# A change to a kernel

A Trainium2 kernel in Tile. Each change is traced through the code before it is run; then its result is given, and at the end why.

## The kernel

This version passes the check below.

~~~python
from contextlib import ExitStack
import concourse.bass as bass
import concourse.tile as tile
from concourse import mybir
from concourse.bass import ds, ts
from concourse._compat import with_exitstack
F32 = mybir.dt.float32
AF = mybir.ActivationFunctionType
ALU = mybir.AluOpType
PSUM = bass.MemoryType.PSUM
DRAM = bass.MemoryType.DRAM
P = 128
H = 512
TB = 2 * H
TP = TB // P
OFF = 4
EPS = 1e-5
PP0 = -1e38
class InOrder:
    def __init__(self, tc, engine):
        self.tc, self.engine = tc, engine
    def __getattr__(self, op):
        issue = getattr(self.engine, op)
        def ordered(*args, **kwargs):
            return self.tc.keep_in_program_order(issue(*args, **kwargs))
        return ordered
@with_exitstack
def tile_rwkv_attn_hadamard_ffn(
    ctx: ExitStack,
    tc: tile.TileContext,
    x: bass.AP,
    xT: bass.AP,
    vecs: bass.AP,
    wrkv: bass.AP,
    wpart: bass.AP,
    w2: bass.AP,
    wo: bass.AP,
    had: bass.AP,
    eye: bass.AP,
    outT: bass.AP,
    n_batch: int,
):
    nc = tc.nc
    NT, C = x.shape
    F = 2 * w2.shape[1] * P
    NB = C // P
    KH = NB // 2
    NF = F // P
    NR = (NF + NB) // 2
    QR = NR // 2
    n_blocks = NT // TB
    per_batch = n_blocks // n_batch
    pe, dve, act, pool, sp = (InOrder(tc, e) for e in (nc.tensor, nc.vector, nc.scalar, nc.gpsimd, nc.sync))
    const = ctx.enter_context(tc.tile_pool(name="const", bufs=1))
    ring_a = ctx.enter_context(tc.tile_pool(name="ring_a", bufs=3))
    small = ctx.enter_context(tc.tile_pool(name="small", bufs=2))
    ps = ctx.enter_context(tc.tile_pool(name="ps", bufs=1, space=PSUM))
    dram = ctx.enter_context(tc.tile_pool(name="dram", bufs=1, space=DRAM))
    part_w = dram.tile([3 * KH + NF, P, 7, KH, P], F32, name="part_w")
    down_w = dram.tile([2, 7, KH, P, QR, P], F32, name="down_w")
    deep_w = dram.tile([5, 7, P, QR, P], F32, name="deep_w")
    stat_d = dram.tile([n_blocks, 2, TB], F32, name="stat_d")
    right = const.tile([P, 2, NR, TB], F32, name="right")
    xnT = const.tile([P, NB, OFF + TB], F32, name="xnT")
    tf = const.tile([P, 4, KH, H], F32, name="tf")
    k_sb, v_sb = (const.tile([P, NB, TB], F32, name=n) for n in ("k_sb", "v_sb"))
    pieces_w = const.tile([P, 8, QR, P], F32, name="pieces_w")
    sa, sb = (const.tile([P, OFF + TB], F32, name=n) for n in ("sa", "sb"))
    e1b, e1 = (const.tile([P, TB], F32, name=n) for n in ("e1b", "e1"))
    banks = [ps.tile([P, H], F32, name=f"bank{b}") for b in range(8)]
    turn = [0]
    NP = NF // 2
    def unit(j):
        return right[:, j // NP, j % NP, :]
    def r_of(h):
        return right[:, h // KH, NP + h % KH, :]
    def row_of(kind, h):
        return r_of(h) if kind == 0 else (k_sb, v_sb)[kind - 1][:, h, :]
    def half_ring(n, *shape):
        flat = pieces_w[:, 4 * (n % 2) : 4 * (n % 2) + 4].rearrange("p u q c -> p (u q c)")
        size = 1
        for d in shape:
            size *= d
        names = [f"d{a}" for a in range(len(shape))]
        return flat[:, 0:size].rearrange(f"p ({' '.join(names)}) -> p {' '.join(names)}", **dict(zip(names, shape)))
    def bank():
        turn[0] += 1
        return banks[(turn[0] - 1) % 8]
    x_tok = k_sb.rearrange("p b t -> p (b t)").rearrange("p (t c) -> p t c", c=C)
    spread = v_sb[:, 0:2, :]
    stage = [v_sb[:, 2 + s // 2, ts(s % 2, H)] for s in range(4)]
    u2_of = [e1b[:, ts(g, H)] for g in range(KH)]
    x22_of = [e1[:, ts(g, H)] for g in range(KH)]
    mix_of = {1: tf.rearrange("p f k t -> p (f k t)").rearrange("p (b t) -> p b t", t=TB)}
    mix_of[2], mix_of[0] = right[:, 0, 0:NB, :], right[:, 0, NB : 2 * NB, :]
    t4_of = {kind: unit(NP + n) for n, kind in enumerate((1, 2, 0))}
    vec = const.tile([P, 5, NB], F32, name="vec")
    omm = const.tile([P, 3, NB], F32, name="omm")
    weff = const.tile([P, NB], F32, name="weff")
    had_sb, eye_sb, ones = (const.tile([P, P], F32, name=n) for n in ("had_sb", "eye_sb", "ones"))
    neg_half = const.tile([P, TP], F32, name="neg_half")
    carry = const.tile([P, NB, 3], F32, name="carry")
    def load_tokens(i):
        sp.dma_start(out=x_tok, in_=x[ds(i * TB, TB), :].rearrange("(p t) c -> p t c", p=P))
    def load_channels(i, t0=0, n=TB):
        dst = xnT[:, :, OFF + t0 : OFF + t0 + n]
        sp.dma_start(out=dst, in_=xT[:, ds(i * TB + t0, n)].rearrange("(b p) t -> p b t", p=P))
    def token_statistics(key, tok):
        m = tok.shape[1]
        st = small.tile([P, TP, nc.vector.BN_STATS_DIM], F32, tag="st", name=f"st_{key}")
        mv = small.tile([P, TP, nc.vector.BN_AGGR_DIM], F32, tag="mv", name=f"mv_{key}")
        rs = small.tile([P, 2, TP], F32, tag="rs", name=f"rs_{key}")
        for t in range(m):
            dve.bn_stats(out=st[:, t, :], in_=tok[:, t, :])
        for t in range(m):
            dve.bn_aggr(out=mv[:, t, :], in_=st[:, t, :])
        dve.tensor_scalar(rs[:, 0, 0:m], mv[:, 0:m, 1], EPS, None, ALU.add)
        pool.tensor_tensor(rs[:, 0, 0:m], rs[:, 0, 0:m], neg_half[:, 0:m], ALU.pow)
        dve.scalar_tensor_tensor(rs[:, 1, 0:m], mv[:, 0:m, 0], -1.0, rs[:, 0, 0:m], ALU.mult, ALU.mult)
        return rs
    def statistics(i):
        rs = token_statistics(i, x_tok)
        sp.dma_start(out=stat_d[i].rearrange("s (p t) -> p s t", p=P), in_=rs)
        sp.dma_start(out=spread, in_=stat_d[i].unsqueeze(0).to_broadcast([P, 2, TB]))
    def token_before(i):
        if i % per_batch == 0:
            dve.memset(xnT[:, :, OFF - 1 : OFF], 0.0)
        else:
            dve.tensor_copy(xnT[:, :, OFF - 1 : OFF], xnT[:, :, OFF + TB - 1 : OFF + TB])
    def normalize():
        for b in range(NB):
            for s, op in ((0, ALU.mult), (1, ALU.add)):
                xb = xnT[:, b, OFF : OFF + TB]
                dve.tensor_tensor(xb, xb, spread[:, s, :], op)
                yield
    HT = H // P
    def load_first_tokens(t, m):
        src = x[ds(t * P, m * P), :].rearrange("(t p) c -> p t c", p=P)
        sp.dma_start(out=x_tok[:, t : t + m, :], in_=src)
    def first_statistics(half):
        return token_statistics(f"f{half}", x_tok[:, half * HT : (half + 1) * HT, :])
    def first_diagonals(half, rs):
        diag = v_sb[:, half, :].rearrange("p (s t q) -> p s t q", s=2, q=P)
        for t in range(HT):
            dve.tensor_scalar(diag[:, 0, t], eye_sb, rs[:, 0, t : t + 1], None, ALU.mult)
            act.activation(diag[:, 1, t], eye_sb, AF.Copy, scale=rs[:, 1, t : t + 1])
        return diag
    def first_spread(diag):
        pts = []
        for s in range(2):
            pts.append(bank())
            pe.matmul(pts[s], lhsT=ones, rhs=diag[:, s].rearrange("p t q -> p (t q)"), start=True, stop=True)
        return pts
    def first_normalized(half, pts):
        for b in range(NB + 1):
            if b < NB:
                xb = xnT[:, b, OFF + half * H : OFF + (half + 1) * H]
                dve.tensor_tensor(xb, xb, pts[0], ALU.mult)
                dve.tensor_tensor(xb, xb, pts[1], ALU.add)
                mix_before(1, b, half * H, H)
            if b:
                mix_here(1, b - 1, half * H, H)
    def mix_before(kind, b, t0=0, n=TB):
        m, before = mix_of[kind][:, b, t0 : t0 + n], xnT[:, b, OFF - 1 + t0 : OFF - 1 + t0 + n]
        act.activation(m, before, AF.Copy, scale=omm[:, kind, b : b + 1])
    def mix_here(kind, b, t0=0, n=TB):
        m, here = mix_of[kind][:, b, t0 : t0 + n], xnT[:, b, OFF + t0 : OFF + t0 + n]
        dve.scalar_tensor_tensor(m, here, vec[:, kind, b : b + 1], m, ALU.mult, ALU.add)
    def mixed_block(kind, b):
        mix_before(kind, b)
        mix_here(kind, b)
    def mixed(kind):
        for b in range(NB):
            mixed_block(kind, b)
    def load_square(i, kind):
        t = half_ring({1: 0, 2: 1, 0: 0}[kind], NB, C)
        sp.dma_start(out=t, in_=wrkv[kind])
        return t
    def projected(kind, w, h, half):
        pt = bank()
        for b in range(NB):
            pe.matmul(
                pt, lhsT=w[:, b, ts(h, P)], rhs=mix_of[kind][:, b, ts(half, H)], start=(b == 0), stop=(b == NB - 1)
            )
        dst = row_of(kind, h)[:, ts(half, H)]
        if kind == 0:
            act.activation(dst, pt, AF.Tanh, scale=0.5)
        else:
            act.copy(dst, pt)
    def wkv(h):
        w_h, u_h = weff[:, h : h + 1], vec[:, 4, h : h + 1]
        r, k, v = (row_of(kind, h) for kind in range(3))
        a0, a1, b0, b1 = sa[:, OFF - 1 : OFF - 1 + TB], sa[:, OFF : OFF + TB], sb[:, OFF - 1 : OFF - 1 + TB], sb[:, OFF : OFF + TB]
        first_a, first_b, last_a, last_b = a0[:, 0:1], b0[:, 0:1], a1[:, TB - 1 : TB], b1[:, TB - 1 : TB]
        tt, stt, scan, copy = dve.tensor_tensor, dve.scalar_tensor_tensor, dve.tensor_tensor_scan, dve.tensor_copy
        cy = [carry[:, h, n : n + 1] for n in range(3)]
        def exp(t):
            act.activation(t, t, AF.Exp)
        copy(first_a, cy[0])
        scan(a1, w_h.to_broadcast([P, TB]), k, first_a, ALU.add, ALU.max)
        tt(b1, k, a1, ALU.subtract)
        yield
        stt(e1b, a0, w_h, a1, ALU.add, ALU.subtract)
        stt(e1, k, u_h, a0, ALU.add, ALU.max)
        stt(k, k, u_h, e1, ALU.add, ALU.subtract)
        tt(e1, a0, e1, ALU.subtract)
        copy(cy[0], last_a)
        yield
        exp(b1)
        exp(e1b)
        yield
        copy(first_a, cy[1])
        tt(a1, b1, v, ALU.mult)
        scan(a1, e1b, a1, first_a, ALU.mult, ALU.add)
        copy(cy[1], last_a)
        yield
        exp(k)
        exp(e1)
        yield
        copy(first_b, cy[2])
        scan(b1, e1b, b1, first_b, ALU.mult, ALU.add)
        copy(cy[2], last_b)
        tt(v, k, v, ALU.mult)
        yield
        num, den = e1, e1b
        tt(den, e1, b0, ALU.mult)
        tt(den, den, k, ALU.add)
        dve.reciprocal(den[:, 0:H], den[:, 0:H])
        yield
        dve.reciprocal(den[:, H:TB], den[:, H:TB])
        yield
        tt(num, e1, a0, ALU.mult)
        tt(num, num, v, ALU.add)
        stt(r, r, 1.0, num, ALU.add, ALU.mult)
        stt(r, r, 0.5, den, ALU.mult, ALU.mult)
        yield
    def quarters(m, first):
        return [m[:, kh * KH : (kh + 1) * KH, first + t * H : first + (t + 1) * H] for kh in range(2) for t in range(2)]
    def by_tile(t):
        return t.rearrange("p (k t) -> p k t", t=H)
    b11, b12, b21, b22 = quarters(xnT, OFF)
    t1, t2, t3, t4 = (tf[:, n] for n in range(4))
    def token_forms():
        sub = ALU.subtract
        pool.tensor_tensor(t1, b12, b11, sub)
        pool.tensor_tensor(t2, b22, t1, sub)
        pool.tensor_tensor(t3, b22, b12, sub)
        pool.tensor_tensor(t4, b21, t2, sub)
    def mix_forms(kind):
        m11, m12, m21, m22 = quarters(mix_of[kind], 0)
        if kind == 1:
            f1, f2 = (by_tile(s[:, OFF : OFF + TB]) for s in (sa, sb))
        else:
            slot = half_ring({2: 1, 0: 0}[kind], 2, KH, H)
            f1, f2 = slot[:, 0], slot[:, 1]
        f4 = by_tile(t4_of[kind])
        right_of[kind] = (m11, m21, m22, f1, f2, m12, f4)
        for out, x, y in ((f1, m12, m11), (f2, m22, f1), (m12, m22, m12), (f4, m21, f2)):
            dve.tensor_tensor(out, x, y, ALU.subtract)
            yield
    right_of = {"up": (b11, b21, b22, t1, t2, t3, t4)}
    def seven(key, w, right, tail, on11, on22, on12):
        m11, m21, m22, f1, f2, f3, f4 = right
        def product(pt, form, right, start):
            for b in range(KH):
                pe.matmul(
                    pt, lhsT=w[:, form, b, :], rhs=right[:, b, :], start=start and b == 0, stop=b == KH - 1,
                    skip_group_check=True,
                )
        s5 = small.tile([P, H], F32, tag="s5", name=f"s5_{key}")
        pa, pf, pb, pc, pd = (bank() for _ in range(5))
        product(pa, 0, m11, True)
        act.copy(pb, pa)
        product(pf, 4, f1, True)
        act.copy(s5, pf)
        product(pb, 5, f2, False)
        act.copy(pc, pb)
        for f in tail:
            f()
        product(pa, 1, m21, False)
        on11(pa)
        product(pb, 3, f3, False)
        act.copy(pd, pb)
        on22(pa, pb, s5)
        product(pc, 6, m22, False)
        on12(pc, s5)
        product(pd, 2, f4, False)
        return pb, pc, pd
    def seven_forms(t, a11, a12, a22, a21):
        sub = ALU.subtract
        pool.tensor_tensor(t[1], a21, a22, ALU.add)
        pool.tensor_tensor(t[2], t[1], a11, sub)
        pool.tensor_tensor(t[3], a12, t[2], sub)
        pool.tensor_tensor(t[0], a11, a21, sub)
    def forms_in(t):
        seven_forms([t[:, n] for n in range(3, 7)], *(t[:, n] for n in range(4)))
    def load_parts(i, n):
        t = ring_a.tile([P, 7, KH, P], F32, tag="a", name=f"part_{i}_{n}")
        if is_first(i, n):
            sp.dma_start(out=t[:, 0:4], in_=wpart[n])
            forms_in(t)
        else:
            sp.dma_start(out=t, in_=part_w[n])
        return t
    def is_first(i, n):
        return i == (1 if n < 3 * KH else 0)
    def keep_parts(i, n, t):
        if is_first(i, n):
            sp.dma_start(out=part_w[n], in_=t)
    def projected_pair(i, n, w, tail, hook):
        keep_parts(i, n, w)
        kind, g = (1, 2, 0)[n // KH], n % KH
        d11, d12, d21, d22 = (row_of(kind, mh * KH + g)[:, ts(t, H)] for mh in range(2) for t in range(2))
        def out(d, p):
            if kind == 0:
                act.activation(d, p, AF.Tanh, scale=0.5)
            else:
                act.copy(d, p)
        def on11(pa):
            out(d11, pa)
            hook()
        def on22(pa, pb, s5):
            dve.tensor_tensor(d22, pb, s5, ALU.add)
            hook()
        def on12(pc, s5):
            dve.tensor_tensor(d12, pc, s5, ALU.add)
            hook()
        pb, pc, pd = seven(f"{i}_r{n}", w, right_of[kind], tail, on11, on22, on12)
        left = [lambda: out(d21, pd)]
        if kind == 0:
            left += [lambda: out(d22, d22), lambda: out(d12, d12)]
        return left
    def up(i, j, w, tail, step):
        keep_parts(i, 3 * KH + j, w)
        h0, h1 = unit(j)[:, 0:H], unit(j)[:, H:TB]
        def on11(pa):
            act.activation(h0, pa, AF.Tanh, scale=0.5)
        def on22(pa, pb, s5):
            dve.scalar_tensor_tensor(h0, h0, 1.0, pa, ALU.add, ALU.mult)
            step()
            dve.tensor_tensor(pb, pb, s5, ALU.add)
        def on12(pc, s5):
            dve.tensor_tensor(pc, pc, s5, ALU.add)
            step()
        pb, pc, pd = seven(f"{i}_{j}", w, right_of["up"], tail, on11, on22, on12)
        return (
            lambda: act.activation(h1, pc, AF.Tanh, scale=0.5),
            lambda: dve.tensor_tensor(h0, h0, pd, ALU.mult),
            lambda: dve.scalar_tensor_tensor(h1, h1, 1.0, pc, ALU.add, ALU.mult),
            lambda: dve.tensor_tensor(h1, h1, pb, ALU.mult),
        )
    fold = [unit(NP + n) for n in range(NP)]
    def fold_load(n, m):
        for a in range(n, m):
            sp.dma_start(out=fold[a].rearrange("p (k c) -> p k c", c=C), in_=w2[:, a])
    def fold_products(n, m):
        left = []
        for part in (fold[a][:, ts(k, C)] for a in range(n, m) for k in range(2)):
            pt = bank()
            pe.matmul(pt, lhsT=had_sb, rhs=part, start=True, stop=True)
            left.append((part, pt))
        return left
    def fold_evict(left):
        for part, pt in left:
            act.mul(part, pt, 0.5 / float(F) ** 0.5)
    def fold_butterflies():
        at, spare = list(fold), e1
        s = 1
        while s < NP:
            for a in range(NP):
                if a & s:
                    continue
                xa, xb = at[a], at[a | s]
                dve.tensor_tensor(spare, xa, xb, ALU.subtract)
                dve.tensor_tensor(xa, xa, xb, ALU.add)
                at[a | s], spare = spare, xb
            s *= 2
        for a in range(NP):
            x0, x1 = at[a][:, 0:C], at[a][:, C : 2 * C]
            dve.tensor_tensor(spare[:, 0:C], x0, x1, ALU.add)
            dve.tensor_tensor(spare[:, C : 2 * C], x0, x1, ALU.subtract)
            at[a], spare = spare, at[a]
        return sorted(enumerate(at), key=lambda p: p[1] is not e1)
    def down_parts(n):
        t = half_ring(n, 7, KH, P)
        if n >= NP:
            sp.dma_start(out=t[:, 0:4], in_=wo[n - NP])
        return t
    def down_forms(j, at, t):
        n, a = at[j] if j < NP else (j, None)
        def keep(form, src):
            far = down_w[n // QR, form : form + src.shape[1], :, :, n % QR, :]
            sp.dma_start(out=far.rearrange("f g p c -> p (f g) c"), in_=src.rearrange("p f g c -> p (f g) c"))
        if n < NP:
            a = a.rearrange("p (k m g c) -> p k m g c", k=2, m=2, c=P)
            seven_forms([t[:, f] for f in range(4)], a[:, 0, 0], a[:, 1, 0], a[:, 1, 1], a[:, 0, 1])
            for form, src in ((0, a[:, 0, 0:1]), (1, a[:, 1]), (3, t[:, 0:4])):
                keep(form, src)
        else:
            forms_in(t)
            keep(0, t)
    PARTS = ((0, 0), (1, 0), (1, 1), (0, 1))
    DEEP = (1, 4, 6, 5, 2)
    def deep_forms(m):
        t = pieces_w[:, 0:7]
        for n, (rh, g) in enumerate(PARTS):
            sp.dma_start(out=t[:, n], in_=down_w[rh, DEEP[m], g])
        forms_in(t)
        return t
    def keep_deep(m, t):
        sp.dma_start(out=deep_w[m].rearrange("f p q c -> p f q c"), in_=t)
    def plain(form):
        return [("plain", form, PARTS[n]) for n in (0, 1, 3, 2)]
    def deep(m, *which):
        return [("deep", m, n) for n in which]
    order = (0, 1, 4, 6, 5, 3, 2)
    whole_program = [p for form in order for p in plain(form)]
    p1 = plain(0)
    program = [p1[0], p1[1], *deep(0, 0, 1), p1[2], *deep(0, 2), p1[3], *deep(0, 3, 4, 5), *deep(1, 0), *deep(0, 6)]
    for m, n in ((1, 1), (2, 0), (1, 2), (2, 1), (1, 3), (1, 4), (2, 2), (1, 5), (2, 3), (2, 4), (2, 5), (1, 6), (2, 6)):
        program += deep(m, n)
    for m, n in ((3, 0), (3, 1), (4, 0), (3, 2), (4, 1), (3, 3), (3, 4), (4, 2), (3, 5), (4, 3), (4, 4), (3, 6), (4, 5)):
        program += deep(m, n)
    p7 = plain(3)
    program += [p7[0], *deep(4, 6), *p7[1:]]
    DEEP_AT = (0, 4, 5, 6, 1, 3, 2)
    def piece(i, u):
        return pieces_w[:, (u + 4 - len(program if i else whole_program)) % 8]
    def load_piece(i, u):
        pieces = program if i else whole_program
        if u < len(pieces):
            kind, form, n = pieces[u]
            src = down_w[n[0], form, n[1]] if kind == "plain" else deep_w[form, DEEP_AT[n]]
            sp.dma_start(out=piece(i, u), in_=src)
    whole, lo, hi = slice(0, H), slice(0, H // 2), slice(H // 2, H)
    x11, x12, x22 = stage[0:2], stage[2:4], x22_of
    x21 = x11
    def quarter(kh, half, rh, cols):
        return right[:, kh, rh * QR : (rh + 1) * QR, ds(half * H + cols.start, cols.stop - cols.start)]
    def parts_of(kh, half):
        return [quarter(kh, half, rh, cols) for rh in range(2) for cols in (lo, hi)]
    def difference(out, x0, x1):
        dve.tensor_tensor(out, x0, x1, ALU.subtract)
    def differences(out, x0, x1):
        for o, p0, p1 in zip(out, x0, x1):
            difference(o, p0, p1)
    def add(slot, pt, cols=whole):
        dve.tensor_tensor(slot[:, cols], pt[:, cols], slot[:, cols], ALU.add)
    class Down:
        def __init__(self, i):
            self.i, self.u = i, 0
        def at(self, mh, g, half):
            return ts(mh * KH + g, P), ds(self.i * TB + half * H, H)
        def residual(self, slots, mh, half):
            for g in range(KH):
                c, t = self.at(mh, g, half)
                sp.dma_start(out=slots[g], in_=xT[c, t])
        def store(self, slot, mh, g, half, cols=whole):
            c, t = self.at(mh, g, half)
            sp.dma_start(out=outT[c, t][:, cols], in_=slot[:, cols])
        def product(self, what, pt, rows, cols, start=False):
            assert what == (program if self.i else whole_program)[self.u]
            load_piece(self.i, self.u + 7)
            self.u += 1
            self.matmuls(pt, self.u - 1, rows, cols, start)
        def matmuls(self, pt, u, rows, cols, start=False):
            w = piece(self.i, u)
            for n in range(QR):
                pe.matmul(
                    pt[:, cols], lhsT=w[:, n, :], rhs=rows[:, n, :], start=start and n == 0, stop=n == QR - 1,
                    skip_group_check=True,
                )
        def plain_step(self, form, g, rh, pts, y, start=False):
            self.product(("plain", form, (rh, g)), pts[g], quarter(*y, rh, whole), whole, start and rh == 0)
        def plain_product(self, form, pts, y, then, start=False):
            for g in range(KH):
                for rh in range(2):
                    self.plain_step(form, g, rh, pts, y, start)
                then(g)
    def down_whole(i, advance, next_parts):
        d = Down(i)
        y11, y12, y21, y22 = (parts_of(kh, half) for kh in range(2) for half in range(2))
        pa, pb, pc = ([bank() for _ in range(KH)] for _ in range(3))
        s5 = [small.tile([P, H], F32, tag="s5", name=f"s5_{i}_d{g}") for g in range(KH)]
        d.residual(x11, 0, 0)
        d.plain_product(0, pa, (0, 0), lambda g: act.copy(pb[g], pa[g]), True)
        differences(y11, y12, y11)
        advance(1)
        next_parts()
        def c11(g):
            add(x11[g], pa[g])
            d.store(x11[g], 0, g, 0)
        d.plain_product(1, pa, (1, 0), c11)
        d.residual(x12, 0, 1)
        d.residual(x22, 1, 1)
        advance(8)
        d.plain_product(4, pc, (0, 0), lambda g: act.copy(s5[g], pc[g]), True)
        differences(y12, y22, y12)
        for g in range(KH):
            add(x22[g], s5[g])
        advance(4)
        d.plain_product(6, pc, (1, 1), lambda g: None)
        differences(y22, y22, y11)
        d.plain_product(5, pb, (1, 1), lambda g: act.copy(u2_of[g], pb[g]))
        differences(y21, y21, y22)
        for g in range(KH):
            add(x12[g], pc[g])
            add(x12[g], u2_of[g])
            d.store(x12[g], 0, g, 1)
        d.residual(x21, 1, 0)
        advance(3)
        def c22(g):
            add(x22[g], pb[g])
            d.store(x22[g], 1, g, 1)
        d.plain_product(3, pb, (0, 1), c22)
        advance(7)
        def c21(g):
            add(x21[g], pb[g])
            d.store(x21[g], 1, g, 0)
        d.plain_product(2, pb, (1, 0), c21)
    class Deep:
        def __init__(self, down, m, banks_of, rights, slots):
            self.m = m
            self.down, (self.a, self.b, self.f), self.q, self.t = down, banks_of, rights, slots
            self.s5 = small.tile([P, H // 2], F32, tag="s5", name=f"s5_{down.i}_d{m}")
        def clear(self):
            for pt in (self.a, self.f):
                act.activation(pt[:, lo], had_sb.unsqueeze(1).to_broadcast([P, 2, P]), AF.Copy, scale=0.0)
        def forms(self, *which):
            q11, q12, q21, q22 = self.q
            t1, t2, t3, t4 = self.t
            for n in which:
                difference(*((t1, q12, q11), (t2, q22, t1), (t3, q22, q12), (t4, q21, t2))[n])
        def step(self, *which):
            q11, q12, q21, q22 = self.q
            t1, t2, t3, t4 = self.t
            a, b, f = self.a, self.b, self.f
            for n in which:
                pt, rows, cols = (
                    (a, q11, lo), (f, t1, lo), (b, t2, hi), (a, q22, hi), (a, q21, lo), (b, t3, hi), (b, t4, lo),
                )[n]
                self.down.product(("deep", self.m, n), pt, rows, cols)
                if n == 0:
                    act.copy(b[:, hi], a[:, lo])
                elif n == 1:
                    act.copy(self.s5, f[:, lo])
                elif n == 2:
                    act.copy(a[:, hi], b[:, hi])
                elif n == 5:
                    act.copy(b[:, lo], b[:, hi])
        def onto(self, slots, *which):
            for g in which:
                add(slots[g], (self.a, self.b)[g])
                dve.tensor_tensor(slots[g][:, hi], slots[g][:, hi], self.s5, ALU.add)
    def down(i, advance, next_parts, last):
        d = Down(i)
        y11, y12, y21, y22 = (parts_of(kh, half) for kh in range(2) for half in range(2))
        pa = [bank() for _ in range(KH)]
        sets = [[bank() for _ in range(3)] for _ in range(2)]
        free = [s.rearrange("p f k c -> p (f k c)")[:, 0 : QR * (H // 2)].rearrange("p (q t) -> p q t", q=QR) for s in (
            ring_a.tile([P, 7, KH, P], F32, tag="a", name=f"right_{i}_{n}") for n in range(3))]
        k_flat, tf_flat = k_sb.rearrange("p b t -> p (b t)"), tf.rearrange("p f k t -> p (f k t)")
        in_k, in_tf = (
            [flat[:, ds(n * QR * H // 2, QR * H // 2)].rearrange("p (q t) -> p q t", q=QR) for n in range(3)]
            for flat in (k_flat, tf_flat)
        )
        d0 = Deep(d, 0, sets[0], y21, [*free, in_tf[0]])
        d1 = Deep(d, 1, sets[1], y11, [*in_k, in_tf[1]])
        d2 = Deep(d, 2, sets[0], y22, [*free, in_tf[2]])
        d3 = Deep(d, 3, sets[1], y22, [*in_k, y22[2]])
        d4 = Deep(d, 4, sets[0], y21, [*free, y21[2]])
        def forms(out, x0, x1, n):
            difference(out[n], x0[n], x1[n])
        def first(g, rh):
            d.plain_step(0, g, rh, pa, (0, 0), True)
        d.residual(x11, 0, 0)
        d.residual(x12, 0, 1)
        d.residual(x22, 1, 1)
        d0.clear()
        d0.forms(0, 1, 2, 3)
        first(0, 0)
        first(0, 1)
        d1.clear()
        add(x11[0], pa[0])
        advance(1)
        d0.step(0, 1)
        first(1, 0)
        for n in (0, 1):
            forms(y11, y12, y11, n)
        d1.forms(0)
        d0.step(2)
        for n in (0, 1):
            forms(y12, y22, y12, n)
        first(1, 1)
        add(x11[1], pa[1])
        for g in range(KH):
            act.copy(u2_of[g], pa[g])
        for n in (2, 3):
            forms(y11, y12, y11, n)
        d1.forms(1)
        d0.step(3, 4)
        d0.onto(x11, 0)
        d1.forms(2, 3)
        d0.step(5)
        d1.step(0)
        d0.step(6)
        for n in (2, 3):
            forms(y12, y22, y12, n)
        d2.forms(0)
        d0.onto(x11, 1)
        d2.clear()
        d2.forms(1)
        d1.step(1)
        d2.step(0)
        d2.forms(2, 3)
        d1.step(2)
        d2.step(1)
        d1.step(3, 4)
        for n in (0, 1):
            forms(y22, y22, y11, n)
        for g in range(KH):
            d.store(x11[g], 0, g, 0)
        d1.onto(x12, 0)
        d1.onto(x22, 0)
        d2.step(2)
        d3.forms(0)
        d1.step(5)
        advance(2)
        d2.step(3)
        forms(y22, y22, y11, 3)
        d2.step(4)
        forms(y22, y22, y11, 2)
        d2.onto(x12, 0)
        d.residual(x21, 1, 0)
        d2.step(5)
        d3.clear()
        for n in (0, 1):
            forms(y21, y21, y22, n)
        d1.step(6)
        d1.onto(x12, 1)
        d1.onto(x22, 1)
        d2.step(6)
        d2.onto(x12, 1)
        d3.step(0)
        d4.clear()
        d3.step(1)
        d3.forms(1)
        d4.forms(0)
        d4.step(0)
        for n in (3, 2):
            forms(y21, y21, y22, n)
        d3.step(2)
        d4.forms(1)
        d4.step(1)
        d3.forms(2)
        d3.step(3)
        advance(2)
        d3.step(4)
        d3.forms(3)
        d4.step(2)
        d4.forms(2)
        d3.onto(u2_of, 0)
        act.copy(pa[0], u2_of[0])
        d3.step(5)
        def c12(g):
            add(x12[g], u2_of[g])
            d.store(x12[g], 0, g, 1)
        c12(0)
        d4.step(3)
        advance(2)
        d4.step(4)
        d4.forms(3)
        d3.step(6)
        d3.onto(u2_of, 1)
        act.copy(pa[1], u2_of[1])
        c12(1)
        d4.step(5)
        d4.onto(x21, 0)
        d.plain_step(3, 0, 0, pa, (0, 1))
        advance(2)
        d4.step(6)
        d4.onto(x21, 1)
        next_parts()
        advance(7)
        def ends(pt, g, cols=whole):
            for slots, half in ((x22, 1), (x21, 0)):
                add(slots[g], pt, cols)
                d.store(slots[g], 1, g, half, cols)
        d.plain_step(3, 0, 1, pa, (0, 1))
        ends(pa[0], 0)
        if not last:
            for rh in range(2):
                d.plain_step(3, 1, rh, pa, (0, 1))
            ends(pa[1], 1)
            return
        other = sets[0][2]
        act.copy(other[:, hi], pa[1][:, hi])
        for pt, cols in ((pa[1], lo), (other, hi)):
            for rh in range(2):
                d.matmuls(pt, d.u + rh, quarter(0, 1, rh, cols), cols)
            ends(pt, 1, cols)
    pool.memset(neg_half, -0.5)
    pool.memset(ones, 1.0)
    load_first_tokens(0, 2)
    load_first_tokens(2, 2)
    sp.dma_start(out=had_sb, in_=had)
    sp.dma_start(out=eye_sb, in_=eye)
    sp.dma_start(out=vec, in_=vecs.rearrange("p (v c) -> p v c", v=5))
    fold_load(0, 2)
    load_channels(0, 0, H)
    fold_load(2, 4)
    w_next = load_square(0, 1)
    load_first_tokens(HT, HT)
    load_channels(0, H, H)
    fold_load(4, NP)
    act.activation(weff, vec[:, 3, :], AF.Exp)
    diag_0 = first_diagonals(0, first_statistics(0))
    dve.tensor_scalar(omm, vec[:, 0:3, :], -1.0, 1.0, ALU.mult, ALU.add)
    dve.tensor_scalar(weff, weff, -1.0, None, ALU.mult)
    token_before(0)
    left = fold_products(0, 1)
    spread_0 = first_spread(diag_0)
    left += fold_products(1, 3)
    first_normalized(0, spread_0)
    fold_evict(left)
    diag_1 = first_diagonals(1, first_statistics(1))
    pending = {}
    for i in range(n_blocks):
        last = i + 1 == n_blocks
        if i % per_batch == 0:
            dve.memset(carry[:, :, 0:1], PP0)
            dve.memset(carry[:, :, 1:3], 0.0)
        pieces = (None for h in range(NB) for _ in wkv(h))
        def step():
            next(pieces, None)
        tail = ()
        if i == 0:
            for kind, after in ((1, 2), (2, 0), (0, None)):
                w = w_next
                if after is not None:
                    w_next = load_square(i, after)
                    if kind != 1:
                        mixed(after)
                if kind == 2:
                    token_forms()
                for n in range(2 * NB):
                    if kind == 1:
                        if n == NB - 1:
                            spread_1 = first_spread(diag_1)
                        if n == NB:
                            left = fold_products(3, 5)
                            first_normalized(1, spread_1)
                            fold_evict(left)
                            mixed(2)
                        projected(kind, w, n % NB, n // NB)
                    else:
                        projected(kind, w, n // 2, n % 2)
                    if kind == 2 and n == 2:
                        fold_evict(fold_products(5, NP))
                        folded = fold_butterflies()
            parts = [load_parts(i, 3 * KH + n) for n in range(2)]
        else:
            def mix_chores(*kinds):
                for kind in kinds:
                    mix_before(kind, 0)
                    for b in range(NB):
                        if b + 1 < NB:
                            mix_before(kind, b + 1)
                        mix_here(kind, b)
                        yield
                    yield from mix_forms(kind)
            for kind in (1, 2) if i == 1 else (1,):
                next(pending[kind])
            chores, hooks = mix_chores(0) if i == 1 else mix_chores(2, 0), [0]
            for n in range(3 * KH):
                parts.append(load_parts(i, n + 2))
                if n == KH:
                    token_forms()
                def hook():
                    hooks[0] += 1
                    for _ in range(1 if i == 1 or hooks[0] % 3 else 2):
                        next(chores, None)
                    if hooks[0] in (9, 11, 12, 14, 15, 17, 18):
                        step()
                tail = projected_pair(i, n, parts.pop(0), tail, hook)
        for j in range(NF):
            if i == 0 and j < NR:
                t = down_parts(0) if j == 0 else t_next
                t_next = down_parts(j + 1) if j + 1 < NR else None
                down_forms(j, folded, t)
            if j + 2 < NF:
                parts.append(load_parts(i, 3 * KH + j + 2))
            if i == 1 and j in (3, 5, 7, 9, 11):
                keep_deep(j // 2 - 1, t)
            if i == 1 and j in (1, 3, 5, 7, 9):
                t = deep_forms(j // 2)
            if j == NF - 1:
                for u in range(7):
                    load_piece(i, u)
            tail = up(i, j, parts.pop(0), tail, step)
        for f in tail:
            f()
        for _ in pieces:
            pass
        def next_tokens():
            token_before(i + 1)
            load_channels(i + 1)
            statistics(i + 1)
            yield
            yield from normalize()
            for kind in (1, 2) if i == 0 else (1,):
                for b in range(NB):
                    mixed_block(kind, b)
                    yield
                pending[kind] = mix_forms(kind)
                for _ in range(3):
                    next(pending[kind])
                    yield
        chores = iter(()) if last else next_tokens()
        def advance(n):
            for _ in range(n):
                next(chores, None)
        def next_parts():
            if not last:
                parts.extend(load_parts(i + 1, n) for n in range(2))
        if not last:
            load_tokens(i + 1)
        if i == 0:
            down_whole(i, advance, next_parts)
        else:
            down(i, advance, next_parts, last)
def kernel(**inputs):
    import numpy as np
    import concourse.bacc as bacc
    from concourse.bass_utils import run_bass_kernel_spmd
    a = {n.split("_", 1)[1]: np.asarray(v) for n, v in inputs.items()}
    x = a["attn_x"]
    B, T, C = x.shape
    vecs = np.stack([a["attn_" + n] for n in ("mu_r", "mu_k", "mu_v", "wkv_w", "wkv_u")])
    vecs = vecs.reshape(5, C // P, P).transpose(2, 0, 1).reshape(P, 5 * (C // P))
    had = np.ones((1, 1), np.float32)
    while had.shape[0] < P:
        had = np.block([[had, had], [had, -had]])
    F, KH = a["ffn_W1"].shape[0], C // P // 2
    def square(w):
        return w.T.reshape(C // P, P, C).transpose(1, 0, 2)
    def parts(w_t):
        return w_t.reshape(2, KH, P, -1)
    w1, w3 = (parts(a["ffn_" + n].T).reshape(2, KH, P, F // P, P) for n in ("W1", "W3"))
    wup = np.stack([w1[0], w1[1], w3[1], w3[0]]).transpose(3, 2, 0, 1, 4)
    wkvr = [parts(a["attn_" + n].T).reshape(2, KH, P, 2, KH, P) for n in ("Wk", "Wv", "Wr")]
    wkvr = [np.stack([w[0, :, :, 0], w[1, :, :, 0], w[1, :, :, 1], w[0, :, :, 1]]).transpose(3, 2, 0, 1, 4) for w in wkvr]
    w2 = a["ffn_W2"].T.reshape(2, F // P // 2, P, C).transpose(2, 1, 0, 3)
    wo = parts(a["attn_Wo"].T).reshape(2, KH, P, 2, KH, P)
    wo = np.stack([wo[0, :, :, 0], wo[1, :, :, 0], wo[1, :, :, 1], wo[0, :, :, 1]]).transpose(1, 2, 0, 3, 4)
    arrays = {
        "x": x.reshape(B * T, C),
        "xT": x.reshape(B * T, C).T,
        "vecs": vecs,
        "wrkv": np.stack([square(a["attn_" + n]) for n in ("Wr", "Wk", "Wv")]),
        "wpart": np.concatenate(wkvr + [wup]),
        "w2": w2,
        "wo": wo,
        "had": had,
        "eye": np.eye(P, dtype=np.float32),
    }
    arrays = {n: np.ascontiguousarray(v) for n, v in arrays.items()}
    nc = bacc.Bacc("TRN2", target_bir_lowering=False, num_devices=1)
    args = {
        n: nc.dram_tensor(n, v.shape, mybir.dt.from_np(v.dtype), kind="ExternalInput").ap() for n, v in arrays.items()
    }
    out = nc.dram_tensor("out", (C, B * T), F32, kind="ExternalOutput").ap()
    with tile.TileContext(nc) as tc:
        tile_rwkv_attn_hadamard_ffn(tc, **args, outT=out, n_batch=B)
    r = run_bass_kernel_spmd(nc, [arrays], core_ids=[0])
    return r.results[0]["out"].T.reshape(B, T, C)
~~~

## The check

Each version is built for the chip and then run in the instruction-level simulator with its race detector on. The run must end, and the outputs must be finite and agree with the reference within bounds. A version can fail by a data race, a semaphore race, a deadlock, NaN or inf, wrong values, a read of memory that it has not written, or a refusal by the build. The simulator fills memory that was never written with NaN and refuses most reads of bytes that still belong to an earlier tile. Tile gives a tile its slot at its first write; tiles of one tag take their slots in the order in which the code first writes them, while other ready work may be reordered; a deadlock over slots is found when the kernel is built.

## Change 1, to the kernel above

~~~diff
--- before.py
+++ after.py
@@ -394,11 +394,9 @@
         if n < NP:
             a = a.rearrange("p (k m g c) -> p k m g c", k=2, m=2, c=P)
             seven_forms([t[:, f] for f in range(4)], a[:, 0, 0], a[:, 1, 0], a[:, 1, 1], a[:, 0, 1])
-            for form, src in ((0, a[:, 0, 0:1]), (1, a[:, 1]), (3, t[:, 0:4])):
-                keep(form, src)
-        else:
-            forms_in(t)
-            keep(0, t)
+            return lambda: [keep(form, src) for form, src in ((0, a[:, 0, 0:1]), (1, a[:, 1]), (3, t[:, 0:4]))]
+        forms_in(t)
+        return lambda: keep(0, t)
     PARTS = ((0, 0), (1, 0), (1, 1), (0, 1))
     DEEP = (1, 4, 6, 5, 2)
     def deep_forms(m):
@@ -784,12 +782,17 @@
                         step()
                 tail = projected_pair(i, n, parts.pop(0), tail, hook)
         for j in range(NF):
-            if i == 0 and j < NR:
-                t = down_parts(0) if j == 0 else t_next
-                t_next = down_parts(j + 1) if j + 1 < NR else None
-                down_forms(j, folded, t)
             if j + 2 < NF:
                 parts.append(load_parts(i, 3 * KH + j + 2))
+            if i == 0 and j <= NR:
+                if j > 1:
+                    keep_down()
+                if j < NR:
+                    t = down_parts(0) if j == 0 else t_next
+                    keep_down = down_forms(j, folded, t)
+                    if j == 0:
+                        keep_down()
+                    t_next = down_parts(j + 1) if j + 1 < NR else None
             if i == 1 and j in (3, 5, 7, 9, 11):
                 keep_deep(j // 2 - 1, t)
             if i == 1 and j in (1, 3, 5, 7, 9):
~~~

### Trace

1. The hunks, in order.
 - `down_forms`: the Pool forms are still issued at the call, but the `keep` DMAs (SBUF to `down_w`) are now returned as a lambda. Buffers: halves of `pieces_w`, the fold units, `e1` and DRAM `down_w`.
 - Main loop, part one: `load_parts(i, 3 * KH + j + 2)` (tag "a", 3 slots) now comes before the down-weight work.
 - Main loop, part two: the guard becomes `j <= NR`. `keep_down()` runs at the next trip for j >= 1 and immediately for j == 0, and `t_next = down_parts(j + 1)` moves to after the forms. No PSUM bank or shape changes.

2. Sizes. `x_tok` needs TP*C elements from NB*TB, which agrees for any C. `stage` uses v_sb blocks 2 and 3 and `PARTS` has g in 0..1, so NB=4 and KH=2 fit. The value of F is not printed. `right` holds 2*NR units of 4 KiB, and `mix_of[0]` needs `right[:, 0, NB : 2*NB]`. Taking NF=16 as the example gives NP=8, NR=10 and QR=5. In general NR = (NF+4)/2 < NF whenever NF > 4, so trip j = NR exists. The loop's `j in (3, 5, 7, 9, 11)` already needs NF above 11.

3. Is every `keep` run exactly once, with the right closure?
 - j=0: forms(0), `keep_down()` at once, then down_parts(1).
 - j=1: `if j > 1` is false, so keep 0 is not repeated; forms(1) binds a new lambda, then down_parts(2).
 - j=2: `keep_down()` runs keep 1, then forms(2), then down_parts(3).
 - j=9: keep 8, then forms(9); `t_next` is None.
 - j=10: keep 9, and `if j < NR` is false.
 Keeps 0..9 each run once. The lambda reads `a`, `t` and `n`, which are locals of one `down_forms` call. `a` is rebound by `a = a.rearrange(...)` before the lambda is made and not afterwards. The main loop's rebinding of `t` does not touch the callee's parameter. `form, src` are bound inside the comprehension and used at once. The sources and `far` slices equal the old ones.

4. Can a half of `pieces_w` be overwritten before its deferred keep reads it? `half_ring` picks `4 * (n % 2)`, and each use by `down_parts` spans 7*2*128 = 1792 of the 2560 floats in a half.
 - Middle trip j=7: keep 6 reads half 0, forms(7) writes half 1, and down_parts(8) then starts `sp.dma_start(out=t[:, 0:4], in_=wo[0])` into half 0. Keep 6 is written before that DMA in the program.
 - forms(7) overwrites half 1, last read by keep 5, issued in trip 6.
 - Trip 8: keep 7 (half 1), forms_in on half 0, down_parts(9) into half 1, after keep 7.
 With the old placement of `t_next`, the load would have preceded keep j-1; the diff moves it after.
 The Trainium skill's page on DMA says two DMAs through one engine are not ordered, and only the full completion semaphore is. These accesses are to a Tile tile in program order keep then load, so the write-after-read dependency becomes a semaphore wait. It closes on `if j > 1: keep_down()` standing above `down_parts(j + 1)`.

5. Does `forms_in(8)` read loaded data? `t = t_next` names half 0, filled in trip 7 by the `wo[0]` load over t[:, 0:4]; forms write t[:, 3..6] and read 0..3. The in-place `t[0]` (index 3, input a21) is written last, after `a21 + a22`. Keep 8 then covers all seven forms. For n < NP the four t entries are forms 3..6 and the other three come from `a`, as the `keep` tuples say.

6. Does `e1` survive? Deferral matters most here, since `wkv` writes `e1` through `stt(e1, k, u_h, a0, ...)` in its second piece, during `up(0, 0)`. Tracing `fold_butterflies` with NP=8: after s=1, at[1] is e1; s=2 and s=4 swap only at[2..7], leaving it. The last loop makes at[0]=f6 with spare f0, at[1]=f0 with spare e1, then at[2]=e1. The sort puts (2, e1) first, so trip j=0 handles it. `if j == 0: keep_down()` issues its DMAs before `up(0, 0)`, so the DVE write of `e1` waits for them. With that line the question closes.

7. Do the other fold units survive one trip longer? They are `unit(NP + n)` = right[:, 1, n]. `up(i, j)` writes `unit(j)`, which is right[:, 0, j] for j < 8. The first write into right[:, 1] is `up(0, 8)`, through `act.activation(h0, pa, ...)`. Keep 7, reading f3 = unit(11) by continuing the loop of step 6, is issued in trip 8 before the call of `up`. Keeps 8 and 9 read only `t`. `wkv` writes `r_of(h)` at index NP + h % KH, that is 8 or 9 of the second axis, outside the fold. For general NP the same holds: keep NP-1 runs at the top of trip NP, before `up(0, NP)`.

8. Does moving `load_parts` forward form a cycle over tag "a"? Parts 0 and 1 are loaded before the loop, part 2 at trip 0 into the third slot. At trip j, part j+2 takes the slot of part j-1. The last accessors of that tile are `keep_parts(j-1)` and the matmuls inside `up(j-1)`. The returned tail closures touch `pc`, `pd`, `pb`, `h0` and `h1`, never `w`. Every accessor precedes the new first write in the program.
 On SP the order is now load j+2, keep j-1 and possibly a `wo` load, then `keep_parts(j)`. Load j+2 waits for `up(j-1)`, which needs only earlier instructions. At j=11, the ACT write of unit(11) waits for keep 7, which follows load 10, which waits for `up(7)`; the chain ends there.
 On Pool, `forms_in` of part j+2 comes before the down forms of j; part j and its forms were issued at an earlier trip, so PE in trip j does not wait on the new Pool work. All edges point backwards.

9. Are consecutive Pool instructions affected? The Trainium skill's GPSIMD page warns that Pool cores are not a barrier to each other when one reads partitions another wrote. Each form reads and writes the same partitions 0..127 in place, so core k reads only its own 16.

10. Is `down_w` complete before its first reader? The first `load_piece` is at j = NF-1 = 15, and the last keep is at j = 10, in the same tracked DRAM tile. For NF=12, the smallest multiple reaching j=11, NR=8 and the readers start at j=11. At i=1, `deep_forms` comes later still. Overwriting `pieces_w` at j=15 by `load_piece` follows keep 9 as well.

11. Any shape or space effect? No tile is added and no operand is new; `keep_down` is always bound at j=0 before its use at j=2. At i >= 1 the guard `i == 0` keeps it from running.

12. Weighing. The riskiest new accesses are the deferred DMA read of `e1`, closed by `if j == 0: keep_down()`, and the deferred read of half (j-1)%2 against the `wo` load, closed by `keep_down()` standing above `down_parts(j + 1)`. The fold-unit read at trip NP also precedes `up(0, NP)`. No fault was found, so the forecast is that the version runs to the end with the same values.

Verdict before the run: it passes the check (chance of passing: 96 in 100).

### Result

The version passed the check. It also gave the right result on a Trainium2 chip.

## Why change 1 passed

A near version produced NaN or inf:

~~~text
NonfiniteError: unnamed has 422 nonfinite elements, 0.6439208984375%
~~~

From that version to this one:

~~~diff
--- before.py
+++ after.py
@@ -786,9 +786,11 @@
                 parts.append(load_parts(i, 3 * KH + j + 2))
             if i == 0 and j <= NR:
-                if j:
+                if j > 1:
                     keep_down()
                 if j < NR:
                     t = down_parts(0) if j == 0 else t_next
                     keep_down = down_forms(j, folded, t)
+                    if j == 0:
+                        keep_down()
                     t_next = down_parts(j + 1) if j + 1 < NR else None
             if i == 1 and j in (3, 5, 7, 9, 11):
~~~

The place where deferral could most easily break is the folded unit in scratch `e1`. `fold_butterflies` sorts it first, so trip 0 handles it. `up(i, j, ...)` calls `step()` twice per trip. The second call in `up(0, 0)` runs `stt(e1, k, u_h, a0, ALU.add, ALU.max)` and `tt(e1, a0, e1, ALU.subtract)`. In this version `if j == 0: keep_down()` issues the DMAs that read `e1` before that call, and Tile makes the DVE write wait.

The near version ran `keep_down()` for unit 0 first at j=1, after those writes. Tile then ordered the DMA after them, so wkv scratch was stored as weights: no race, wrong contents. Column 0 of `a0` is `PP0 = -1e38`, so column 0 of `e1` is about -1e38 and lands in form 0.

The message names no tile. Its 422 and 0.6439208984375% give 65536 elements, the size of a `[P, H]` bank. One output row holds 512 values, so overflow in that row of a form-0 product is the likely site. The deciding rule comes from the code: a deferred read must precede, in program order, the next write of its buffer.

The other deferred reads hold because `keep_down()` stands above `down_parts(j + 1)` and before `up(0, NP)`.

The trace in hindsight. Step 6 decided it, and its account of `e1` is what the near run shows; its `fold_butterflies` trace recounts correctly. Three side statements are false. Step 4 says that with the old placement of `t_next` the load would have preceded keep j-1: the old place, between `t = ...` and `down_forms(...)`, would still stand below `keep_down()` at the top of the block, so what protects the half is that position of `keep_down()`, not the move of `t_next`. Step 10 takes "For NF=12, the smallest multiple reaching j=11": NP would be 6, and at s=2, a=4 `fold_butterflies` indexes `at[6]` of a list of six. With NP a power of two, the smallest such NF is 16. Step 9 says each form works "in place": for `n < NP`, `seven_forms` reads a fold unit and writes a half of `pieces_w`; the shared partitions still hold. NF=16 was an assumption, since F is not printed. The pass settles the slot question of step 8 for the tested shape. For the chip, the reported right result stands by itself.

To carry over. When a DMA that reads a buffer is deferred past other calls, find the next writer of that buffer under every alias, including scratch borrowed by another phase, and check that the read is still issued before it. Tile keeps whichever order the program gives a read and a write of the same bytes of a tile, so a late read gets the new contents without any race.
